# A change to a kernel

A Trainium2 kernel in raw Bass. Each change is traced through the code before it is run; then its result is given, and at the end why.

## The inputs

The reference program's inputs, by name, type and shape:

~~~text
x: float32 [4, 256, 128]
fside_16xSxS_0: float32 [16, 256, 256]
cond_64: float32 [4, 64]
mask_BxS_bk0: bool [4, 256]
mask_BxS_bf1: bool [4, 256]
L0_cond_g_in: float32 [128]
L0_cond_null_attn_bias: float32 [16]
L0_cond_Wq: float32 [128, 1024]
L0_cond_Wkv: float32 [128, 128]
L0_cond_Wo: float32 [1024, 128]
L0_cond_g_out: float32 [128]
L1_cond_g_norm: float32 [128]
L1_cond_Wq: float32 [128, 1024]
L1_cond_Wkv: float32 [128, 128]
L1_cond_q_scale: float32 [64]
L1_cond_k_scale: float32 [64]
L1_cond_null_attn_bias: float32 [16]
L1_cond_w0: float32 [1, 128]
L1_cond_b0: float32 [128]
L1_cond_g0: float32 [128]
L1_cond_w1: float32 [128, 128]
L1_cond_b1: float32 [128]
L1_cond_g1: float32 [128]
L1_cond_w2: float32 [128, 16]
L1_cond_b2: float32 [16]
L1_cond_Wout: float32 [1024, 128]
L1_cond_g_out: float32 [128]
L2_cond_wt: float32 [8, 128]
L2_cond_wg: float32 [8, 64]
L2_cond_w_gate: float32 [8, 128, 64]
L2_cond_w_up: float32 [8, 128, 64]
L2_cond_w_down: float32 [8, 64, 128]
L2_cond_sw_gate: float32 [128, 128]
L2_cond_sw_up: float32 [128, 128]
L2_cond_sw_down: float32 [128, 128]
L3_cond_wt: float32 [8, 128]
L3_cond_wg: float32 [8, 64]
L3_cond_w_gate: float32 [8, 128, 64]
L3_cond_w_up: float32 [8, 128, 64]
L3_cond_w_down: float32 [8, 64, 128]
L3_cond_sw_gate: float32 [128, 128]
L3_cond_sw_up: float32 [128, 128]
L3_cond_sw_down: float32 [128, 128]
~~~

## The kernel

This version passes the check below. Parts that the changes do not touch are left out, as marked.

~~~python
from contextlib import ExitStack
import numpy as np
import concourse.bass as bass
from concourse import mybir
F32 = mybir.dt.float32
F32R = mybir.dt.float32r
U8 = mybir.dt.uint8
ALU = mybir.AluOpType
ACT = mybir.ActivationFunctionType
AX = mybir.AxisListType
P = 128
B, N, D = 4, 256, 128
H, DH = 16, 64
INNER = H * DH
TILES = B * N // P
COLS = (P + 2, 2 * P + 2)
E, M, SM, G = 8, 64, 128, 64
EPS = 1e-5
FAR = 1e30
HEADS = 2 * H
# ... lines 21 to 23 left out
def attention_order():
    at = {}
    def put(step, kind, n):
        at.setdefault(step % HEADS, []).append((kind, n, step >= HEADS))
# ... lines 28 to 30 left out
    for n, (half, first, k) in enumerate(quads):
        put(first + k - 1 + 3, "T", n)
    for half in range(2):
        put(half * H + H - 1 + 4, "Z", half)
    for n, (half, first, k) in enumerate(quads):
        put(first + k - 1 + 5, "V", n)
    put(4, "v", 0)
    for half in range(2):
        last = half * H + H - 1
        put(last + 6, "Y", half)
# ... lines 41 to 66 stand in the diff
        self.kinds = kinds
        self.steady = len(self.items(1))
        assert self.steady % 2 == 0
    def items(self, s):
        return [it for it in turn(s) if it[0] in self.kinds]
    def use(self, s, kind, n, late=False):
        if isinstance(s, int) and (s < 1 or s > LAST - 2):
            before = sum(len(self.items(i)) for i in range(-1, s))
            count = before + self.items(s).index((kind, n, late))
# ... lines 76 to 82 stand in the diff
class Chain:
    def __init__(self, eng, sem):
        self.eng, self.sem, self.base, self.n = eng, sem, 0, 0
    def __call__(self, instruction):
        instruction.then_inc(self.sem, 1)
        self.n += 1
        return instruction
    def settle(self):
        self.eng.wait_ge(self.sem, self.base + self.n)
    def enter(self, iteration, per_iteration):
        self.before, self.per = self.base + self.n, per_iteration
        self.base, self.n = self.before + iteration * per_iteration, 0
    def leave(self, iterations):
        assert self.n == self.per, (self.n, self.per)
        self.base, self.n = self.before + iterations * self.per, 0
# ... lines 98 to 100 left out
def _build(nc, ctx, a, out):
    def sb(name, shape, dt=F32):
        return ctx.enter_context(nc.sbuf_tensor("sb_" + name, shape, dt))
    def sem(name):
        return ctx.enter_context(nc.semaphore(name))
    bank = [ctx.enter_context(nc.psum_tensor(f"bank{i}", [P, 512], F32)) for i in range(8)]
    s_bank, t_bank, o_bank, p_bank = bank[0:2], bank[2:4], bank[4:6], bank[6:8]
    ident = sb("ident", [P, P])
    x_sb = sb("x", [P, TILES, D])
    with ExitStack() as first:
        bias0 = first.enter_context(nc.sbuf_tensor("sb_bias0", [P, H, P], F32))
        bias1 = first.enter_context(nc.sbuf_tensor("sb_bias1", [P, H, N], F32))
    moe = Moe(sb, sem, bank, ident, x_sb)
# ... lines 114 to 116 left out
    def sb(name, shape, dt=F32):
        return attention.enter_context(nc.sbuf_tensor("sb_" + name, shape, dt))
# ... lines 119 to 121 left out
    wo = [sb(f"wo{i}", [P, H // 2, D]) for i in range(2)]
    gain_in = sb("gain_in", [P, 2])
    gain_out = sb("gain_out", [P, 2, D])
    qk_scale = sb("qk_scale", [P, 2, DH])
    k_gain = sb("k_gain", [P, DH])
    null_kv = sb("null_kv", [2, DH])
    null_sq = sb("null_sq", [2, DH])
    null_k = sb("null_k", [2, 2, DH])
    null_split = sb("null_split", [2, 2, 4, DH], F32R)
    null_cols = sb("null_cols", [P, 2, 2, 2], F32R)
    null_s = sb("null_s", [2, 4])
    null_v = sb("null_v", [H, H, DH])
    null_bias = sb("null_bias", [P, 2, H])
    mask_u8 = sb("mask_u8", [P, 2, B, N], U8)
    mask = sb("mask", [P, 2, B, N])
    toep = sb("toep", [P, H, N])
    nb = [sb("nb0", [P, H, COLS[0]]), sb("nb1", [P, H, COLS[1]])]
    minus_half = sb("minus_half", [P, 2 * H + 2])
    stats = sb("stats", [P, 6])
    mv = sb("mv", [P, 2, 2])
    var_e = sb("var_e", [P, 2])
    rstd = sb("rstd", [P, 2])
    out_st = sb("out_st", [P, 6])
# ... lines 145 to 147 left out
    xn = sb("xn", [P, 2, D])
# ... lines 149 to 155 left out
    kv = sb("kv", [P, P])
# ... lines 157 to 171 left out
    ln_sb = sb("ln", [P, 2, D])
    pos_rows = sb("pos_rows", [2, N])
    w0b0 = sb("w0b0", [2, D])
    mlp_rows = sb("mlp_rows", [P, 3, D])
    w1 = sb("w1", [D, D])
# ... lines 177 to 195 stand in the diff
    t_free = [sem("t_free0"), sem("t_free1")]
    p_ready = sem("p_ready")
    p_free = [sem("p_free0"), sem("p_free1")]
    xn_hi, q_hi, k_hi_done = sem("xn_hi"), sem("q_hi"), sem("k_hi_done")
    sq_done, norms_ready, rq_ready = sem("sq_done"), sem("norms_ready"), sem("rq_ready")
# ... lines 201 to 203 left out
    s_ready, masked, probs = sem("s_ready"), sem("masked"), sem("probs")
# ... lines 205 to 210 left out
    attention.close()
    moe.allocate(permanent)
    def wait_apart(eng, waits):
        for which, value in waits:
# ... lines 215 to 229 stand in the diff
        sp.dma_start(bias1[:], a["bias"][:, P:N, :].rearrange("h q k -> q h k")).then_inc(loaded["bias1"], 16)
# ... lines 231 to 237 stand in the diff
                                      ap=[[N + P - 1, P], [P * (N + P), H], [1, N]])).then_inc(toep_loaded, 16)
        sp.wait_ge(nb_ready, B * 8)
        moe.load(sp, a)
# ... lines 241 to 256 stand in the diff
            (qk_scale[:, 0], a["L1_cond_q_scale"].partition_broadcast(P)),
            (qk_scale[:, 1], a["L1_cond_k_scale"].partition_broadcast(P)),
            (null_bias[:, 0], a["L0_cond_null_attn_bias"].partition_broadcast(P)),
# ... lines 260 to 278 stand in the diff
                tile = 2 * s + 2 - n
                if kind in ("xn", "q", "K", "Z", "X"):
                    count, pairs, slot = T_RING.use(s, kind, n, is_late)
                    src = t_bank[slot]
                if kind in ("kv", "q0", "q1"):
                    count, pairs, slot = P_RING.use(s, kind, n, is_late)
                    src = p_bank[slot]
                    lay = layer if n == 1 else next_layer
                before = (s - 1, 0) if n == 1 else (s, 1)
                first = isinstance(s, int) and s < 0
                if kind == "xn":
                    act.wait_ge(t_ready, count + 1)
                    act.activation(xnT_hi[:, n], src[:, 0:P], ACT.Copy).then_inc(xn_hi, 1)
                if kind == "kv":
                    act.wait_ge(p_ready, count + 1)
# ... lines 294 to 296 left out
                    act.activation(kv[:], src[:, 0:P], ACT.Copy).then_inc(kv_copied, 1)
                    act.wait_ge(kv_copied, tile + 1)
                    act.sem_inc(p_free[slot], 1)
                    if lay == 1:
                        if not (isinstance(s, int) and s == B - 1):
                            act.wait_ge(norms_ready, tile - 2 * B)
                        act.activation(sq[:, INNER:], kv[:, 0:DH], ACT.Square).then_inc(sq_done, 1)
                if kind in ("q0", "q1"):
                    c = int(kind[1])
                    act.wait_ge(p_ready, count + 1)
                    if lay == 0:
                        if not first:
                            act.wait_ge(t_ready, T_RING.use(before[0], "q", 4 * before[1] + 3)[0] + 1)
                        act.activation(q_split[:, c * 8:c * 8 + 8, 0], src[:].rearrange("p (h d) -> p h d", d=DH),
# ... lines 311 to 317 stand in the diff
                        act.wait_ge(t_ready, T_RING.use(before[0], "K", before[1])[0] + 1)
                    act.activation(k_split[:, 0:2], kn[:].unsqueeze(1).to_broadcast([P, 2, DH]), ACT.Copy)\
                        .then_inc(k_hi_done, 1)
                    if lay == 1:
                        act.activation(q_split[:, :, 0], qn[:], ACT.Copy).then_inc(q_hi, 1)
                if kind == "q" and n % 2 == 0:
                    act.wait_ge(t_ready, count + 1)
                    act.activation(qT[:, n // 4, 4 * (n % 4):4 * (n % 4) + 4].rearrange("p h q -> p (h q)"), src[:],
                                   ACT.Copy).then_inc(t_free[slot], 1)
                if kind == "K":
                    act.wait_ge(t_ready, count + 1)
                    at = slice(2 + n * P, 2 + n * P + P)
                    act.activation(k_hi[:, at], src[:, 0:P], ACT.Copy).then_inc(k_placed, 1)
                    act.activation(k_lo[:, at], src[:, P:2 * P], ACT.Copy).then_inc(t_free[slot], 1)
                if kind == "v":
# ... lines 333 to 336 left out
                    act.activation(v_sb[:, n], kv[:, DH:P], ACT.Copy).then_inc(v_placed, 1)
                if kind == "S":
                    half, h = divmod(n, H)
                    act.wait_ge(masked, s * HEADS + HEADS + n + 1)
                    act.activation(prob[half][:, h], t_sb[:, n % 4, 0:COLS[half]], ACT.Exp, scale=-1.0,
                                   bias=low[:, n:n + 1], accum_out=total[:, n:n + 1]).then_inc(probs, 1)
                if kind == "Z":
                    act.wait_ge(t_ready, count + 1)
                    act.activation(nullT[:], src[0:H, 0:P], ACT.Copy).then_inc(t_free[slot], 1)
                if kind == "X":
                    act.wait_ge(t_ready, count + 1)
                    act.activation(oT[:, 4 * (n % 2):4 * (n % 2) + 4].rearrange("p h q -> p (h q)"), src[:],
                                   ACT.Copy).then_inc(t_free[slot], 1)
        def place_null(layer):
            if layer == 1:
# ... lines 352 to 359 stand in the diff
        answer(B - 1, 0, 0, 1)
        place_null(1)
        answer(B, 1, 0, 1)
        with act.Fori(B + 1, 2 * B - 1) as s:
            answer(s, 1, 1, 1)
        answer(2 * B - 1, 1, 1, None)
        answer(2 * B, None, 1, None)
# ... lines 367 to 386 stand in the diff
            tile, cols = sources[layer][half]
            hs = slice(4 * g, 4 * g + 4)
            keys = COLS[half] - 2
            pool.tensor_tensor(
                nb[half][:, hs, 2:],
                mask[:, layer, bass.ds(s - layer * B, 1), 0:keys].to_broadcast([P, 4, keys]),
                tile[:, hs, cols], ALU.subtract).then_inc(nb_ready, 1)
        def answer(s, layer, tail_layer, next_layer):
            for kind, n, is_late in turn(s):
                b = s - 1 if is_late else s
                tile = 2 * s + 2 - n
                if kind == "stats":
                    pool.wait_ge(stats_ready, tile + 1)
                    pool.tensor_tensor(rstd[:, n:n + 1], var_e[:, n:n + 1], minus_half[:, 0:1], ALU.pow)\
                        .then_inc(rstd_ready, 1)
# ... lines 402 to 407 stand in the diff
                        .then_inc(out_rstd, 1)
                if kind == "S" and n % 4 == 3 and next_layer is not None and not (isinstance(s, int) and s < 0):
                    half, g = divmod(n // 4, 4)
                    if isinstance(s, int) and s == B - 1 and n == 3:
# ... lines 412 to 418 stand in the diff
        with pool.Fori(1, B - 1) as s:
            answer(s, 0, 0, 0)
        answer(B - 1, 0, 0, 1)
        answer(B, 1, 0, 1)
# ... lines 423 to 425 left out
        answer(2 * B, None, 1, None)
        moe.gpsimd(pool)
    @block.vector
    def _(dve):
# ... lines 430 to 451 stand in the diff
            chain(dve.tensor_copy(w_hi[layer][:], wqkv[:]))
# ... lines 453 to 506 stand in the diff
            dve.wait_ge(masked, (layer * B + 1) * HEADS)
            for half in range(2):
                chain(dve.tensor_scalar(nb[half][:, :, 0], null_bias[:, layer], -1.0, None, ALU.mult))
            chain.settle()
        def answer(s, layer, tail_layer, next_layer):
            for kind, n, is_late in turn(s):
# ... lines 513 to 515 left out
                if kind in ("xn", "q", "T"):
                    count, pairs, slot = T_RING.use(s, kind, n, is_late)
                    src = t_bank[slot]
                if kind in ("q0", "q1", "W"):
                    count, pairs, slot = P_RING.use(s, kind, n, is_late)
                    src = p_bank[slot]
# ... lines 522 to 527 stand in the diff
                    chain(dve.bn_aggr(mv[:, n], stats[:]))
                    chain.settle()
                    dve.tensor_scalar(var_e[:, n:n + 1], mv[:, n, 1:2], EPS, None, ALU.add)\
                        .then_inc(stats_ready, 1)
                if kind == "norm":
                    dve.wait_ge(rstd_ready, tile + 1)
                    dve.tensor_scalar(xn[:, n], x_tile(tile - lay * 2 * B), mv[:, n, 0:1], rstd[:, n:n + 1],
                                      ALU.subtract, ALU.mult).then_inc(xn_ready, 1)
                if kind == "xn":
                    dve.wait_ge(xn_hi, tile + 1)
                    dve.tensor_tensor(xnT_lo[:, n], src[:, 0:P], xnT_hi[:, n].bitcast(F32), ALU.subtract)\
                        .then_inc(t_free[slot], 1)
                if kind in ("q0", "q1") and lay == 0:
                    c = int(kind[1])
                    hs = slice(c * 8, c * 8 + 8)
                    dve.wait_ge(q_hi, tile * 2 + c + 1)
                    dve.tensor_tensor(q_split[:, hs, 1], src[:].rearrange("p (h d) -> p h d", d=DH),
                                      q_split[:, hs, 0].bitcast(F32), ALU.subtract).then_inc(p_free[slot], 1)
                if kind == "sums" and lay == 1:
                    dve.wait_ge(sq_done, (tile - 2 * B) * 3 + 3)
# ... lines 548 to 553 stand in the diff
                        if not first:
                            dve.wait_ge(k_hi_done, tile)
                        dve.tensor_scalar(kn[:], kv[:, 0:DH], -0.125, None, ALU.mult).then_inc(qn_ready, 1)
                    else:
                        dve.wait_ge(rq_ready, tile - 2 * B + 1)
                        dve.wait_ge(k_hi_done, tile)
                        dve.scalar_tensor_tensor(kn[:], kv[:, 0:DH], rq[:, n, H:H + 1],
                                                 k_gain[:], ALU.mult, ALU.mult).then_inc(k_normed, 1)
# ... lines 562 to 564 left out
                        for c in range(2):
                            _, _, slot = P_RING.use(s, f"q{c}", n)
                            hs = slice(c * 8, c * 8 + 8)
                            dve.tensor_tensor(qn[:, hs], p_bank[slot][:].rearrange("p (h d) -> p h d", d=DH),
                                              rq[:, n, hs].unsqueeze(2).to_broadcast([P, 8, DH]), ALU.mult)\
                                .then_inc(p_free[slot], 1)
                        for c in range(2):
                            _, pairs, slot = P_RING.use(s, f"q{c}", n)
# ... lines 573 to 578 stand in the diff
                    if lay == 1:
                        dve.wait_ge(q_hi, 4 * B + tile - 2 * B + 1)
                        dve.tensor_tensor(q_split[:, :, 1], qn[:], q_split[:, :, 0].bitcast(F32), ALU.subtract)\
                            .then_inc(q_split_ready, 1)
                if kind == "q" and n % 2 == 1:
                    dve.wait_ge(t_ready, count + 1)
                    dve.tensor_copy(qT[:, n // 4, 4 * (n % 4):4 * (n % 4) + 4].rearrange("p h q -> p (h q)"), src[:])\
                        .then_inc(t_free[slot], 1)
                if kind == "S":
                    half, h = divmod(n, H)
                    waits = [(s_ready, s * HEADS + n + 1), (probs, s * HEADS + n - 3 + CREDIT)]
                    if first_turn(s) and n < 4:
                        waits.pop()
                    if h % 4 == 0:
                        waits.append((nb_ready, s * 8 + half * 4 + h // 4 + 1))
# ... lines 594 to 602 left out
                if kind == "Y":
                    half = n
                    dve.wait_ge(probs, b * HEADS + half * H + H + CREDIT)
                    hs = slice(half * H, half * H + H)
# ... lines 607 to 614 left out
                if kind == "W":
                    half = n
                    dve.wait_ge(p_ready, count + 1)
                    chain(dve.bn_stats(out_st[:], src[:, 0:D]))
                    wait_apart(dve, [(dve_step, chain.base + chain.n)])
                    chain(dve.bn_aggr(out_mv[:, half], out_st[:]))
# ... lines 621 to 627 stand in the diff
                    dve.wait_ge(p_free[slot], pairs + 1 + CREDIT)
                    lay = tail_layer if is_late else layer
                    chain(dve.tensor_tensor(ln_sb[:, half], ln_sb[:, half], gain_out[:, lay], ALU.mult))
                    chain.settle()
# ... lines 632 to 639 stand in the diff
            answer(s, 0, 0, 0)
        chain.leave(B - 2)
        answer(B - 1, 0, 0, 1)
        null_column(1)
# ... lines 644 to 647 left out
        chain.leave(B - 2)
        answer(2 * B - 1, 1, 1, None)
        answer(2 * B, None, 1, None)
        moe.vector(dve, chain)
# ... lines 652 to 679 stand in the diff
                tile = 2 * s + 2 - n
                lay = layer if n == 1 else next_layer
                if kind in T_RING.kinds:
                    count, pairs, slot = T_RING.use(s, kind, n, is_late)
                    dst = t_bank[slot]
                    if kind == "q":
                        tile, lay = 2 * s + 2 - n // 4, layer if n // 4 == 1 else next_layer
                    pe.wait_ge(t_free[slot], pairs + CREDIT)
                if kind in P_RING.kinds:
# ... lines 689 to 694 stand in the diff
                if kind in ("kv", "q0", "q1"):
                    if kind == "kv":
                        _, pairs, slot = T_RING.use(s, "xn", n)
                        pe.wait_ge(t_free[slot], pairs + 1 + CREDIT)
                        pe.wait_ge(w_staged, lay + 1)
                    start, width = {"q0": (0, 512), "q1": (512, 512), "kv": (INNER, P)}[kind]
                    for i, (lhs, rhs) in enumerate(((xnT_hi, w_hi), (xnT_hi, w_lo), (xnT_lo, w_hi))):
                        ins = pe.matmul(dst[:, 0:width], lhs[:, n], rhs[lay][:, start:start + width],
                                        start=(i == 0), stop=(i == 2))
                    ins.then_inc(p_ready, 1)
                if kind == "q":
                    g = n % 4
                    if lay == 0:
                        _, pairs, slot = P_RING.use(s, f"q{g // 2}", n // 4)
# ... lines 709 to 711 left out
                    for j in range(4):
                        ins = pe.transpose(dst[:, j * P:j * P + P],
                                           q_split[:, 4 * g + j].rearrange("p a d -> p (a d)").bitcast(F32), ident[:])
                    ins.then_inc(t_ready, 1)
                if kind == "K":
                    pe.wait_ge(k_split_ready, tile + 1)
                    for c in range(2):
                        ins = pe.transpose(dst[:, c * P:c * P + P],
# ... lines 720 to 722 left out
                if kind == "S":
                    half, h = divmod(n, H)
                    if h == 0:
                        where, m = (s - 1, 0) if half == 0 else (s, 1)
                        for wanted in (("q", 4 * m + 2), ("q", 4 * m + 3), ("K", m)):
                            _, pairs, slot = T_RING.use(where, *wanted)
# ... lines 729 to 743 left out
                if kind == "V":
                    half, first, k = QUADS[n]
                    where = s - 1 if is_late and not late("T", n) else s
                    _, pairs, slot = T_RING.use(where, "T", n, late("T", n))
# ... lines 748 to 750 left out
                    for j in range(4):
# ... lines 752 to 755 left out
                        ins = pe.matmul(bk[:, (h % 8) * DH:(h % 8) * DH + DH], pT[:, n % 2, j], v_sb[:, kb],
                                        start=(h % 8 == 0 and kb == 0), stop=False, skip_group_check=True)
                    ins.then_inc(v_done, 1)
                if kind == "Z":
                    pe.wait_ge(probs, b * HEADS + n * H + H + CREDIT)
                    pe.transpose(dst[0:H, 0:P], prob[n][:, :, 0], ident[:]).then_inc(t_ready, 1)
                if kind == "Y":
                    where = s - 1 if is_late and not late("Z", n) else s
                    _, pairs, slot = T_RING.use(where, "Z", n, late("Z", n))
                    pe.wait_ge(t_free[slot], pairs + 1 + CREDIT)
# ... lines 766 to 768 left out
                if kind == "X":
                    half, c = divmod(n, 2)
                    pe.wait_ge(o_ready, b * 4 + half * 2 + c + 1 + CREDIT)
                    for j in range(4):
                        ins = pe.transpose(dst[:, j * P:j * P + P], o_sb[:, (4 * c + j) * P:(4 * c + j) * P + P],
                                           ident[:])
# ... lines 775 to 780 stand in the diff
                    for j in range(H // 2):
                        ins = pe.matmul(dst[:, 0:D], oT[:, j], wo[lay][:, j], start=(j == 0),
# ... lines 783 to 788 stand in the diff
            work(s, 0, 0, 0)
        work(B - 1, 0, 0, 1)
        pe.wait_ge(null_placed, 4)
        work(B, 1, 0, 1)
        with pe.Fori(B + 1, 2 * B - 1) as s:
            work(s, 1, 1, 1)
        work(2 * B - 1, 1, 1, None)
# ... lines 796 to 804 stand in the diff
class Moe:
    WEIGHT_WORDS = 2 * (2 * DOWN_TILES * P + DOWN_TILES * D + 2 * E) + B + B * P + EXPERT_TILES * P + E * E
    def __init__(self, sb, sem, bank, ident, x_sb):
        self.bank, self.ident, self.x_sb = bank, ident, x_sb
# ... lines 809 to 816 left out
        self.loaded = sem("moe_loaded")
# ... lines 818 to 863 left out
        bank = self.bank
        for layer in range(2):
# ... lines 866 to 892 left out
        bank, score, red = self.bank, self.score, self.red
# ... lines 894 to 898 left out
        for layer in range(2):
# ... lines 900 to 977 left out
        bank, ident = self.bank, self.ident
        pe.wait_ge(self.attended, 1)
        for layer in range(2):
# ... lines 981 to 1058 left out
    pos_rows = np.ones((2, N), np.float32)
    pos_rows[0] = np.arange(N - 1, -1, -1)
# ... lines 1061 to 1085 left out
~~~

## The check

Each version is built for the chip and then run in the instruction-level simulator with its race detector on. The run must end, and the outputs must be finite and agree with the reference within bounds. A version can fail by a data race, a semaphore race, a deadlock, NaN or inf, wrong values, a read of memory that it has not written, or a refusal by the build. The simulator fills memory that was never written with NaN and refuses most reads of bytes that still belong to an earlier tile.

## Change 1, to the kernel above

~~~diff
--- before.py
+++ after.py
@@ -41,26 +41,34 @@
         put(last + 8, "X", 2 * half)
         put(last + 8, "X", 2 * half + 1)
         put(last + 12, "W", half)
+        put(last + 14, "out", half)
         n, first = 1 - half, half * H
         for step, kind in ((0, "stats"), (1, "norm"), (2, "xn"), (5, "kv"), (6, "q0"), (6, "q1"), (7, "sums"),
-                           (9, "apply")):
+                           (9, "apply"), (10, "split")):
             put(first + step, kind, n)
         for g in range(4):
-            put(first + 10 + g, "q", 4 * n + g)
+            put(first + 10 + (g + 1) // 2 + (g > 1), "q", 4 * n + g)
     put(5, "v", 1)
     put(H - 2, "K", 1)
     put(HEADS - 1, "K", 0)
     return quads, [item for i in range(HEADS) for item in at[i]]
 QUADS, ORDER = attention_order()
-PREPARES = ("stats", "norm", "xn", "kv", "q0", "q1", "sums", "apply", "q", "K")
+PREPARES = ("stats", "norm", "xn", "kv", "q0", "q1", "sums", "apply", "split", "q", "K")
 def prepares_next(item):
     kind, n, late = item
     return kind in PREPARES and (n < 4 if kind == "q" else n == 0) and not late
 LAST = 2 * B
+FIRST_ONLY = {2: ("h", 0), 4: ("hn", 0), 6: ("hs", 0), 7: ("ht", 0), 9: ("h", 1), 11: ("hn", 1), 13: ("hs", 1),
+              14: ("ht", 1), 16: ("table", 0), 20: ("w1", 0)}
 def turn(s):
     if not isinstance(s, int):
         return ORDER
-    return [it for it in ORDER if (prepares_next(it) or s >= 0) and (not it[2] or s > 0) and (it[2] or s < LAST)
+    order = []
+    for it in ORDER:
+        order.append(it)
+        if s == 0 and it[0] == "S" and it[1] in FIRST_ONLY:
+            order.append((*FIRST_ONLY[it[1]], False))
+    return [it for it in order if (prepares_next(it) or s >= 0) and (not it[2] or s > 0) and (it[2] or s < LAST)
             and (not prepares_next(it) or s < LAST - 1)]
 class Ring:
     def __init__(self, kinds):
@@ -76,7 +84,7 @@
             return count, count // 2, count % 2
         c = sum(len(self.items(i)) for i in (-1, 0)) - self.steady + self.items(1).index((kind, n, late))
         return s * self.steady + c, s * (self.steady // 2) + c // 2, c % 2
-T_RING = Ring(("xn", "q", "K", "T", "Z", "X"))
+T_RING = Ring(("xn", "q", "K", "T", "Z", "X", "h", "ht", "table"))
 P_RING = Ring(("kv", "q0", "q1", "W"))
 def late(kind, n):
     return (kind, n, True) in ORDER
@@ -177,19 +185,22 @@
     w2 = sb("w2", [D, H])
     b2 = sb("b2", [H, 1])
     mh = sb("mh", [P, 2, D])
+    mlp_mv = sb("mlp_mv", [P, 2, 2])
+    mlp_var = sb("mlp_var", [P, 2])
+    mlp_r = sb("mlp_r", [P, 2])
     flat = qn[:].rearrange("p h d -> p (h d)")
     me = flat[:, 0:2 * D].rearrange("p (n d) -> p n d", d=D)
     mhT = flat[:, 2 * D:2 * D + N]
     table = sb("table", [H, N + P])
     scratch = nc.dram_tensor("bias_table", [H, P, N + P], F32, kind="Internal").ap()
-    loaded = {n: sem("loaded_" + n) for n in ("start", "mlp", "wqkv0", "wqkv1", "attn", "bias0", "bias1", "moe")}
+    loaded = {n: sem("loaded_" + n) for n in ("x", "start", "wo", "mlp", "wqkv0", "wqkv1", "attn", "bias0", "bias1", "moe")}
     dve_step, act_step, pool_step = sem("dve_step"), sem("act_step"), sem("pool_step")
     w_staged = sem("w_staged")
     consts_ready = sem("consts_ready")
     mlp_pe, mlp_dve, mlp_act, mlp_pool = sem("mlp_pe"), sem("mlp_dve"), sem("mlp_act"), sem("mlp_pool")
     table_stored, toep_loaded, bias_cut = sem("table_stored"), sem("toep_loaded"), sem("bias_cut")
     null_ready, null_T, null_placed = sem("null_ready"), sem("null_T"), sem("null_placed")
-    nb_edges = sem("nb_edges")
+    null_scaled = sem("null_scaled")
     stats_ready, rstd_ready = sem("stats_ready"), sem("rstd_ready")
     xn_ready, xnT_ready = sem("xn_ready"), sem("xnT_ready")
     t_ready = sem("t_ready")
@@ -215,15 +226,12 @@
             eng.wait_ge(which, value)
         eng.sem_inc(passed, 1)
     block = ctx.enter_context(nc.Block())
-    CONSTS = 6
+    CONSTS = 5
     @block.sync
     def _(sp):
         for given_back in (*t_free, *p_free, v_done, probs, o_ready, moe.hidden, moe.added):
             sp.sem_inc(given_back, CREDIT)
-        sp.dma_start(x_sb[:], a["x"].rearrange("(t p) d -> p t d", p=P)).then_inc(loaded["start"], 16)
-        sp.dma_start(ident[:], a["ident"]).then_inc(loaded["start"], 16)
-        sp.dma_start(mask_u8[:, 0], a["mask0"].partition_broadcast(P)).then_inc(loaded["start"], 16)
-        sp.dma_start(mask_u8[:, 1], a["mask1"].partition_broadcast(P)).then_inc(loaded["start"], 16)
+        sp.dma_start(x_sb[:], a["x"].rearrange("(t p) d -> p t d", p=P)).then_inc(loaded["x"], 16)
         sp.dma_start(wqkv[:, 0:INNER], a["L0_cond_Wq"]).then_inc(loaded["wqkv0"], 16)
         sp.dma_start(wqkv[:, INNER:], a["L0_cond_Wkv"]).then_inc(loaded["wqkv0"], 16)
         sp.dma_start(bias0[:], a["bias"][:, 0:P, 0:P].rearrange("h q k -> q h k")).then_inc(loaded["bias0"], 16)
@@ -231,7 +239,8 @@
         sp.wait_ge(w_staged, 1)
         sp.dma_start(wqkv[:, 0:INNER], a["L1_cond_Wq"]).then_inc(loaded["wqkv1"], 16)
         sp.dma_start(wqkv[:, INNER:], a["L1_cond_Wkv"]).then_inc(loaded["wqkv1"], 16)
-        sp.wait_ge(mlp_dve, MLP_DVE_TABLE)
+        _, pairs, slot = T_RING.use(0, "table", 0)
+        sp.wait_ge(t_free[slot], pairs + 1 + CREDIT)
         sp.dma_start(scratch, table[:].unsqueeze(1).to_broadcast([H, P, N + P])).then_inc(table_stored, 16)
         sp.wait_ge(table_stored, 16)
         sp.dma_start(toep[:], bass.AP(tensor=scratch.tensor, offset=P - 1,
@@ -241,16 +250,11 @@
         moe.store(sp, out, stored)
     @block.scalar
     def _(act):
-        act.dma_start(pos_rows[:], a["pos_rows"]).then_inc(loaded["mlp"], 16)
-        act.dma_start(w0b0[0:1, :], a["L1_cond_w0"]).then_inc(loaded["mlp"], 16)
-        act.dma_start(w0b0[1:2, :], a["L1_cond_b0"].rearrange("(o d) -> o d", o=1)).then_inc(loaded["mlp"], 16)
-        for n, name in enumerate(("g0", "g1", "b1")):
-            act.dma_start(mlp_rows[:, n], a["L1_cond_" + name].partition_broadcast(P)).then_inc(loaded["mlp"], 16)
-        act.dma_start(w1[:], a["L1_cond_w1"]).then_inc(loaded["mlp"], 16)
-        act.dma_start(w2[:], a["L1_cond_w2"]).then_inc(loaded["mlp"], 16)
-        act.dma_start(b2[:], a["L1_cond_b2"].rearrange("(h o) -> h o", o=1)).then_inc(loaded["mlp"], 16)
+        act.dma_start(gain_in[:, 0:1], a["L0_cond_g_in"].rearrange("(d o) -> d o", o=1)).then_inc(loaded["start"], 16)
+        act.dma_start(ident[:], a["ident"]).then_inc(loaded["start"], 16)
+        act.dma_start(mask_u8[:, 0], a["mask0"].partition_broadcast(P)).then_inc(loaded["start"], 16)
+        act.dma_start(mask_u8[:, 1], a["mask1"].partition_broadcast(P)).then_inc(loaded["start"], 16)
         loads = [
-            (gain_in[:, 0:1], a["L0_cond_g_in"].rearrange("(d o) -> d o", o=1)),
             (gain_in[:, 1:2], a["L1_cond_g_norm"].rearrange("(d o) -> d o", o=1)),
             (gain_out[:, 0], a["L0_cond_g_out"].partition_broadcast(P)),
             (gain_out[:, 1], a["L1_cond_g_out"].partition_broadcast(P)),
@@ -260,19 +264,20 @@
             (null_bias[:, 1], a["L1_cond_null_attn_bias"].partition_broadcast(P)),
             (null_kv[:], a["null_key_rows"]),
             (null_v[:].rearrange("h a d -> h (a d)"), a["null_v_blocks"]),
-            (wo[0][:], a["L0_cond_Wo"].rearrange("(j p) d -> p j d", p=P)),
-            (wo[1][:], a["L1_cond_Wout"].rearrange("(j p) d -> p j d", p=P)),
         ]
         assert len(loads) == ATTN_LOADS
         for dst, src in loads:
             act.dma_start(dst, src).then_inc(loaded["attn"], 16)
-        for layer in range(2):
-            act.wait_ge(mlp_dve, MLP_DVE_H[layer])
-            act.activation(me, mh[:], ACT.Exp, scale=-1.0).then_inc(mlp_act, 1)
-        act.wait_ge(null_T, 1)
-        act.activation(null_cols[:].rearrange("p l c k -> p (l c k)"), o_bank[0][:, 0:8], ACT.Copy)\
-            .then_inc(act_step, 1)
-        act.wait_ge(act_step, 1)
+        act.dma_start(pos_rows[:], a["pos_rows"]).then_inc(loaded["mlp"], 16)
+        act.dma_start(w0b0[0:1, :], a["L1_cond_w0"]).then_inc(loaded["mlp"], 16)
+        act.dma_start(w0b0[1:2, :], a["L1_cond_b0"].rearrange("(o d) -> o d", o=1)).then_inc(loaded["mlp"], 16)
+        for n, name in enumerate(("g0", "g1", "b1")):
+            act.dma_start(mlp_rows[:, n], a["L1_cond_" + name].partition_broadcast(P)).then_inc(loaded["mlp"], 16)
+        act.dma_start(w1[:], a["L1_cond_w1"]).then_inc(loaded["mlp"], 16)
+        act.dma_start(w2[:], a["L1_cond_w2"]).then_inc(loaded["mlp"], 16)
+        act.dma_start(b2[:], a["L1_cond_b2"].rearrange("(h o) -> h o", o=1)).then_inc(loaded["mlp"], 16)
+        act.dma_start(wo[0][:], a["L0_cond_Wo"].rearrange("(j p) d -> p j d", p=P)).then_inc(loaded["wo"], 16)
+        act.dma_start(wo[1][:], a["L1_cond_Wout"].rearrange("(j p) d -> p j d", p=P)).then_inc(loaded["wo"], 16)
         def answer(s, layer, tail_layer, next_layer):
             for kind, n, is_late in turn(s):
                 b = s - 1 if is_late else s
@@ -311,7 +316,10 @@
                                        ACT.Copy).then_inc(q_hi, 1)
                     else:
                         act.activation(sq[:, c * 512:c * 512 + 512], src[:], ACT.Square).then_inc(sq_done, 1)
-                if kind == "apply":
+                if kind == "hn":
+                    act.wait_ge(mlp_dve, MLP_DVE_H[n])
+                    act.activation(me, mh[:], ACT.Exp, scale=-1.0).then_inc(mlp_act, 1)
+                if kind == "split":
                     lay = layer if n == 1 else next_layer
                     act.wait_ge(qn_ready, tile + 1)
                     if not first:
@@ -352,8 +360,12 @@
                 act.wait_ge(s_ready, B * HEADS)
             act.activation(k_hi[:, 0:2], null_cols[:, layer, 0], ACT.Copy).then_inc(null_placed, 1)
             act.activation(k_lo[:, 0:2], null_cols[:, layer, 1], ACT.Copy).then_inc(null_placed, 1)
+        answer(-1, None, None, 0)
+        act.wait_ge(null_T, 1)
+        act.activation(null_cols[:].rearrange("p l c k -> p (l c k)"), o_bank[0][:, 0:8], ACT.Copy)\
+            .then_inc(act_step, 1)
+        act.wait_ge(act_step, 1)
         place_null(0)
-        answer(-1, None, None, 0)
         answer(0, 0, None, 0)
         with act.Fori(1, B - 1) as s:
             answer(s, 0, 0, 0)
@@ -367,20 +379,7 @@
         moe.scalar(act)
     @block.gpsimd
     def _(pool):
-        fill = -FAR
-        pool.wait_ge(loaded["bias0"], 16)
-        pool.affine_select(out=bias0[:], in_=bias0[:], compare_op=ALU.is_ge, fill=fill, base=0,
-                           pattern=[[0, H], [-1, P]], channel_multiplier=1).then_inc(bias_cut, 1)
-        pool.wait_ge(loaded["bias1"], 16)
-        pool.affine_select(out=bias1[:, :, P:N], in_=bias1[:, :, P:N], compare_op=ALU.is_ge, fill=fill, base=0,
-                           pattern=[[0, H], [-1, P]], channel_multiplier=1).then_inc(bias_cut, 1)
-        pool.wait_ge(bias_cut, 2)
-        pool.wait_ge(consts_ready, CONSTS)
-        for layer in range(2):
-            pool.wait_ge(mlp_dve, MLP_DVE_VAR[layer])
-            pool.tensor_tensor(rstd[:], var_e[:], minus_half[:, 0:2], ALU.pow).then_inc(mlp_pool, 1)
-        pool.wait_ge(null_ready, 1)
-        pool.tensor_tensor(null_s[:, 1:2], null_s[:, 0:1], minus_half[0:2, 0:1], ALU.pow).then_inc(mlp_pool, 1)
+        pool.wait_ge(consts_ready, 1)
         sources = (((bias0, slice(0, P)), (bias1, slice(0, N))), ((toep, slice(P, N)), (toep, slice(0, N))))
         def cut(s, layer, half, g):
             wait_apart(pool, [(masked, s * HEADS + half * H + 4 * g + 4)])
@@ -402,6 +401,9 @@
                 if kind == "sums" and (layer if n == 1 else next_layer) == 1:
                     pool.wait_ge(norms_ready, tile - 2 * B + 1)
                     pool.tensor_tensor(rq[:, n], ss[:, n], minus_half[:, 0:H + 1], ALU.pow).then_inc(rq_ready, 1)
+                if kind == "h":
+                    pool.wait_ge(mlp_dve, MLP_DVE_VAR[n])
+                    pool.tensor_tensor(mlp_r[:], mlp_var[:], minus_half[:, 0:2], ALU.pow).then_inc(mlp_pool, 1)
                 if kind == "W":
                     pool.wait_ge(out_stats, b * 2 + n + 1)
                     pool.tensor_tensor(out_r[:, n:n + 1], out_var[:, n:n + 1], minus_half[:, 0:1], ALU.pow)\
@@ -412,7 +414,15 @@
                         pool.wait_ge(toep_loaded, 16)
                     cut(s + 1, next_layer, half, g)
         answer(-1, None, None, 0)
-        for half in range(2):
+        pool.wait_ge(null_ready, 1)
+        pool.tensor_tensor(null_s[:, 1:2], null_s[:, 0:1], minus_half[0:2, 0:1], ALU.pow).then_inc(null_scaled, 1)
+        pool.wait_ge(consts_ready, CONSTS)
+        for half, tile in enumerate((bias0, bias1)):
+            pool.wait_ge(loaded[f"bias{half}"], 16)
+            pool.affine_select(out=tile[:, :, half * P:half * P + P], in_=tile[:, :, half * P:half * P + P],
+                               compare_op=ALU.is_ge, fill=-FAR, base=0, pattern=[[0, H], [-1, P]],
+                               channel_multiplier=1).then_inc(bias_cut, 1)
+            pool.wait_ge(bias_cut, half + 1)
             for g in range(4):
                 cut(0, 0, half, g)
         answer(0, 0, None, 0)
@@ -430,22 +440,23 @@
         chain = Chain(dve, dve_step)
         dve.memset(minus_half[:], -0.5).then_inc(consts_ready, 1)
         dve.memset(table[:], -FAR).then_inc(masked, HEADS)
-        dve.memset(nb[0][:], FAR).then_inc(consts_ready, 1)
-        dve.memset(nb[1][:], FAR).then_inc(consts_ready, 1)
-        dve.wait_ge(loaded["start"], 64)
-        for layer in range(2):
-            dve.tensor_scalar(mask[:, layer], mask_u8[:, layer], -FAR, FAR, ALU.mult, ALU.add)\
-                .then_inc(consts_ready, 1)
-        dve.wait_ge(loaded["attn"], 16 * ATTN_LOADS)
-        chain(dve.tensor_tensor(k_gain[:], qk_scale[:, 0], qk_scale[:, 1], ALU.mult))
-        chain.settle()
-        dve.tensor_scalar(k_gain[:], k_gain[:], -8.0, None, ALU.mult).then_inc(consts_ready, 1)
-        chain(dve.tensor_tensor(null_sq[:], null_kv[:], null_kv[:], ALU.mult))
-        chain.settle()
-        chain(dve.tensor_reduce(null_s[:, 0:1], null_sq[:], AX.X, ALU.add))
-        chain.settle()
-        dve.tensor_scalar(null_s[:, 0:1], null_s[:, 0:1], 1e-24, None, ALU.max).then_inc(null_ready, 1)
+        dve.memset(nb[0][:, :, 0:2], FAR).then_inc(consts_ready, 1)
+        dve.memset(nb[1][:, :, 0:2], FAR).then_inc(consts_ready, 1)
+        def null_norm():
+            dve.wait_ge(loaded["attn"], 16 * ATTN_LOADS)
+            chain(dve.tensor_tensor(k_gain[:], qk_scale[:, 0], qk_scale[:, 1], ALU.mult))
+            chain.settle()
+            chain(dve.tensor_scalar(k_gain[:], k_gain[:], -8.0, None, ALU.mult))
+            chain(dve.tensor_tensor(null_sq[:], null_kv[:], null_kv[:], ALU.mult))
+            chain.settle()
+            chain(dve.tensor_reduce(null_s[:, 0:1], null_sq[:], AX.X, ALU.add))
+            chain.settle()
+            dve.tensor_scalar(null_s[:, 0:1], null_s[:, 0:1], 1e-24, None, ALU.max).then_inc(null_ready, 1)
         def split_weights(layer):
+            if layer == 0:
+                dve.wait_ge(loaded["start"], 64)
+            else:
+                dve.wait_ge(loaded["attn"], 16 * ATTN_LOADS)
             dve.wait_ge(loaded[f"wqkv{layer}"], 32)
             chain(dve.tensor_scalar(wqkv[:], wqkv[:], gain_in[:, layer:layer + 1], None, ALU.mult))
             chain.settle()
@@ -453,54 +464,22 @@
             chain.settle()
             dve.tensor_tensor(w_lo[layer][:], wqkv[:], w_hi[layer][:].bitcast(F32), ALU.subtract)\
                 .then_inc(w_staged, 1)
-        def layer_norm_stats(src, half, signal):
-            chain(dve.bn_stats(stats[:], src))
-            wait_apart(dve, [(dve_step, chain.base + chain.n)])
-            chain(dve.bn_aggr(mv[:, half], stats[:]))
-            chain.settle()
-            dve.tensor_scalar(var_e[:, half:half + 1], mv[:, half, 1:2], EPS, None, ALU.add).then_inc(signal, 1)
-        split_weights(0)
-        psum_h = [bank[2 + n][:, 0:D] for n in range(2)]
-        for layer in range(2):
-            dve.wait_ge(mlp_pe, MLP_PE_H[layer])
-            if layer == 1:
-                dve.wait_ge(loaded["mlp"], 16 * 9)
-                for n in range(2):
-                    chain(dve.tensor_tensor(mh[:, n], psum_h[n], mlp_rows[:, 2], ALU.add))
-                chain.settle()
-            for n in range(2):
-                layer_norm_stats(psum_h[n] if layer == 0 else mh[:, n], n, mlp_dve)
-            dve.wait_ge(mlp_pool, layer + 1)
-            if layer == 0:
-                dve.wait_ge(loaded["mlp"], 16 * 9)
-            for n in range(2):
-                chain(dve.tensor_scalar(mh[:, n], psum_h[n] if layer == 0 else mh[:, n], mv[:, n, 0:1],
-                                        rstd[:, n:n + 1], ALU.subtract, ALU.mult))
-            chain.settle()
-            dve.tensor_tensor(mh[:], mh[:], mlp_rows[:, layer].unsqueeze(1).to_broadcast([P, 2, D]), ALU.mult)\
-                .then_inc(mlp_dve, 1)
-            dve.wait_ge(mlp_act, layer + 1)
-            chain(dve.tensor_scalar(me, me, 1.0, None, ALU.add))
-            chain.settle()
-            chain(dve.reciprocal(me, me))
-            chain.settle()
-            dve.tensor_tensor(mh[:], mh[:], me, ALU.mult).then_inc(mlp_dve, 1)
-            dve.wait_ge(mlp_pe, MLP_PE_T[layer])
-            dve.tensor_copy(mhT, bank[4][:, 0:N]).then_inc(mlp_dve, 1)
-        dve.wait_ge(mlp_pe, MLP_PE_TABLE)
-        dve.wait_ge(masked, HEADS)
-        dve.tensor_scalar(table[:, 0:N], bank[5][0:H, 0:N], b2[:], None, ALU.add).then_inc(mlp_dve, 1)
-        split_weights(1)
-        chain(dve.tensor_scalar(null_k[:, 0], null_kv[:], -0.125, None, ALU.mult))
-        dve.wait_ge(mlp_pool, 3)
-        dve.wait_ge(consts_ready, CONSTS)
-        chain(dve.scalar_tensor_tensor(null_k[:, 1], null_kv[:], null_s[:, 1:2], k_gain[0:2], ALU.mult, ALU.mult))
-        chain.settle()
-        twice = null_k[:].unsqueeze(2).to_broadcast([2, 2, 2, DH])
-        chain(dve.tensor_copy(null_split[:, :, 0:2], twice))
-        chain.settle()
-        dve.tensor_tensor(null_split[:, :, 2:4], twice, null_split[:, :, 0:2].bitcast(F32), ALU.subtract)\
-            .then_inc(null_ready, 1)
+        def null_rows():
+            chain(dve.tensor_scalar(null_k[:, 0], null_kv[:], -0.125, None, ALU.mult))
+            dve.wait_ge(null_scaled, 1)
+            chain(dve.scalar_tensor_tensor(null_k[:, 1], null_kv[:], null_s[:, 1:2], k_gain[0:2], ALU.mult,
+                                           ALU.mult))
+            chain.settle()
+            twice = null_k[:].unsqueeze(2).to_broadcast([2, 2, 2, DH])
+            chain(dve.tensor_copy(null_split[:, :, 0:2], twice))
+            chain.settle()
+            dve.tensor_tensor(null_split[:, :, 2:4], twice, null_split[:, :, 0:2].bitcast(F32), ALU.subtract)\
+                .then_inc(null_ready, 1)
+        def masks():
+            dve.wait_ge(loaded["start"], 64)
+            for layer in range(2):
+                dve.tensor_scalar(mask[:, layer], mask_u8[:, layer], -FAR, FAR, ALU.mult, ALU.add)\
+                    .then_inc(consts_ready, 1)
         def x_tile(index):
             return x_sb[:, bass.ds(index, 1), :].rearrange("p a d -> p (a d)")
         def null_column(layer):
@@ -522,6 +501,7 @@
                 before = (s - 1, 0) if n == 1 else (s, 1)
                 first = isinstance(s, int) and s < 0
                 if kind == "stats":
+                    dve.wait_ge(loaded["x"], 16)
                     x_t = x_tile(tile - lay * 2 * B)
                     chain(dve.bn_stats(stats[:], x_t))
                     wait_apart(dve, [(dve_step, chain.base + chain.n)])
@@ -548,6 +528,51 @@
                     chain(dve.tensor_reduce(ss[:, n], sq[:].rearrange("p (h d) -> p h d", d=DH), AX.X, ALU.add))
                     chain.settle()
                     dve.tensor_scalar(ss[:, n], ss[:, n], 1e-24, None, ALU.max).then_inc(norms_ready, 1)
+                if kind == "h":
+                    dve.wait_ge(loaded["mlp"], 16 * 9)
+                    dve.wait_ge(t_ready, T_RING.use(s, kind, n)[0] + 1)
+                    pairs, slot = T_RING.use(s, kind, n)[1:]
+                    flat_h = mh[:].rearrange("p n d -> p (n d)")
+                    if n == 0:
+                        dve.tensor_copy(flat_h, t_bank[slot][:, 0:2 * D]).then_inc(t_free[slot], 1)
+                    else:
+                        dve.tensor_tensor(mh[:], t_bank[slot][:, 0:2 * D].rearrange("p (n d) -> p n d", d=D),
+                                          mlp_rows[:, 2].unsqueeze(1).to_broadcast([P, 2, D]), ALU.add)\
+                            .then_inc(t_free[slot], 1)
+                    dve.wait_ge(t_free[slot], pairs + 1 + CREDIT)
+                    for c in range(2):
+                        chain(dve.bn_stats(out_st[:], mh[:, c]))
+                        chain.settle()
+                        chain(dve.bn_aggr(mlp_mv[:, c], out_st[:]))
+                        chain.settle()
+                    dve.tensor_scalar(mlp_var[:], mlp_mv[:, :, 1], EPS, None, ALU.add).then_inc(mlp_dve, 1)
+                if kind == "hn":
+                    dve.wait_ge(mlp_pool, n + 1)
+                    for c in range(2):
+                        chain(dve.tensor_scalar(mh[:, c], mh[:, c], mlp_mv[:, c, 0:1], mlp_r[:, c:c + 1],
+                                                ALU.subtract, ALU.mult))
+                    chain.settle()
+                    dve.tensor_tensor(mh[:], mh[:], mlp_rows[:, n].unsqueeze(1).to_broadcast([P, 2, D]), ALU.mult)\
+                        .then_inc(mlp_dve, 1)
+                if kind == "hs":
+                    dve.wait_ge(mlp_act, n + 1)
+                    chain(dve.tensor_scalar(me, me, 1.0, None, ALU.add))
+                    chain.settle()
+                    chain(dve.reciprocal(me, me))
+                    chain.settle()
+                    dve.tensor_tensor(mh[:], mh[:], me, ALU.mult).then_inc(mlp_dve, 1)
+                if kind == "ht":
+                    count, _, slot = T_RING.use(s, kind, n)
+                    dve.wait_ge(t_ready, count + 1)
+                    dve.tensor_copy(mhT, t_bank[slot][:, 0:N]).then_inc(t_free[slot], 1)
+                if kind == "table":
+                    count, _, slot = T_RING.use(s, kind, n)
+                    dve.wait_ge(t_ready, count + 1)
+                    dve.wait_ge(masked, HEADS)
+                    dve.tensor_scalar(table[:, 0:N], t_bank[slot][0:H, 0:N], b2[:], None, ALU.add)\
+                        .then_inc(t_free[slot], 1)
+                if kind == "w1":
+                    split_weights(1)
                 if kind == "apply":
                     if lay == 0:
                         dve.wait_ge(kv_copied, tile + 1)
@@ -573,6 +598,7 @@
                             dve.wait_ge(p_free[slot], pairs + 1 + CREDIT)
                         dve.wait_ge(k_normed, tile - 2 * B + 1)
                         dve.sem_inc(qn_ready, 1)
+                if kind == "split":
                     dve.wait_ge(k_hi_done, tile + 1)
                     dve.tensor_tensor(k_split[:, 2:4], kn[:].unsqueeze(1).to_broadcast([P, 2, DH]),
                                       k_split[:, 0:2].bitcast(F32), ALU.subtract).then_inc(k_split_ready, 1)
@@ -621,7 +647,10 @@
                     chain.settle()
                     dve.tensor_scalar(out_var[:, half:half + 1], out_mv[:, half, 1:2], EPS, None, ALU.add)\
                         .then_inc(out_stats, 1)
-                if kind == "W":
+                if kind == "out":
+                    half = n
+                    _, pairs, slot = P_RING.use(s, "W", half, is_late)
+                    src = p_bank[slot]
                     dve.wait_ge(out_rstd, b * 2 + half + 1)
                     dve.tensor_scalar(ln_sb[:, half], src[:, 0:D], out_mv[:, half, 0:1], out_r[:, half:half + 1],
                                       ALU.subtract, ALU.mult).then_inc(p_free[slot], 1)
@@ -632,8 +661,12 @@
                     x_t = x_tile(2 * b + half - lay * 2 * B)
                     chain(dve.tensor_tensor(x_t, x_t, ln_sb[:, half], ALU.add))
                     chain.settle()
+        split_weights(0)
+        answer(-1, None, None, 0)
+        masks()
+        null_norm()
+        null_rows()
         null_column(0)
-        answer(-1, None, None, 0)
         answer(0, 0, None, 0)
         with dve.Fori(1, B - 1) as s:
             chain.enter(s - 1, DVE_CHAIN[0])
@@ -652,28 +685,6 @@
     @block.tensor
     def _(pe):
         pe.wait_ge(loaded["start"], 64)
-        pe.wait_ge(loaded["mlp"], 16 * 9)
-        for n in range(2):
-            pe.matmul(bank[2 + n][:, 0:D], pos_rows[:, n * P:n * P + P], w0b0[:], start=True, stop=True)\
-                .then_inc(mlp_pe, 1)
-        for layer in range(2):
-            pe.wait_ge(mlp_dve, MLP_DVE_SILU[layer])
-            for n in range(2):
-                pe.transpose(bank[4][:, n * P:n * P + P], mh[:, n], ident[:]).then_inc(mlp_pe, 1)
-            pe.wait_ge(mlp_dve, MLP_DVE_T[layer])
-            if layer == 0:
-                for n in range(2):
-                    pe.matmul(bank[2 + n][:, 0:D], mhT[:, n * P:n * P + P], w1[:], start=True, stop=True)\
-                        .then_inc(mlp_pe, 1)
-            else:
-                pe.matmul(bank[5][0:H, 0:N], w2[:], mhT, start=True, stop=True).then_inc(mlp_pe, 1)
-        pe.wait_ge(null_ready, 2)
-        for layer in range(2):
-            for c in range(2):
-                ins = pe.transpose(o_bank[0][:, 4 * layer + 2 * c:4 * layer + 2 * c + 2],
-                                   null_split[:, layer, 2 * c:2 * c + 2].rearrange("p a d -> p (a d)").bitcast(F32),
-                                   ident[0:2, 0:2])
-        ins.then_inc(null_T, 1)
         def work(s, layer, tail_layer, next_layer):
             for kind, n, is_late in turn(s):
                 b = s - 1 if is_late else s
@@ -689,6 +700,25 @@
                     count, pairs, slot = P_RING.use(s, kind, n, is_late)
                     dst = p_bank[slot]
                     pe.wait_ge(p_free[slot], pairs + CREDIT)
+                if kind == "h":
+                    pe.wait_ge(loaded["mlp"], 16 * 9)
+                    for c in range(2):
+                        lhs, rhs = (pos_rows[:, c * P:c * P + P], w0b0[:]) if n == 0 else \
+                            (mhT[:, c * P:c * P + P], w1[:])
+                        if n == 1:
+                            _, pairs, copied = T_RING.use(s, "ht", 0)
+                            pe.wait_ge(t_free[copied], pairs + 1 + CREDIT)
+                        ins = pe.matmul(dst[:, c * D:c * D + D], lhs, rhs, start=True, stop=True)
+                    ins.then_inc(t_ready, 1)
+                if kind == "ht":
+                    pe.wait_ge(mlp_dve, MLP_DVE_SILU[n])
+                    for c in range(2):
+                        ins = pe.transpose(dst[:, c * P:c * P + P], mh[:, c], ident[:])
+                    ins.then_inc(t_ready, 1)
+                if kind == "table":
+                    _, pairs, copied = T_RING.use(s, "ht", 1)
+                    pe.wait_ge(t_free[copied], pairs + 1 + CREDIT)
+                    pe.matmul(dst[0:H, 0:N], w2[:], mhT, start=True, stop=True).then_inc(t_ready, 1)
                 if kind == "xn":
                     pe.wait_ge(xn_ready, tile + 1)
                     pe.transpose(dst[:, 0:P], xn[:, n], ident[:]).then_inc(t_ready, 1)
@@ -775,6 +805,7 @@
                     ins.then_inc(t_ready, 1)
                 if kind == "W":
                     lay = tail_layer if is_late else layer
+                    pe.wait_ge(loaded["wo"], 32)
                     for c in range(2):
                         _, pairs, slot = T_RING.use(s, "X", 2 * n + c, is_late)
                         pe.wait_ge(t_free[slot], pairs + 1 + CREDIT)
@@ -783,6 +814,13 @@
                                         stop=(j == H // 2 - 1))
                     ins.then_inc(p_ready, 1)
         work(-1, None, None, 0)
+        pe.wait_ge(null_ready, 2)
+        for layer in range(2):
+            for c in range(2):
+                ins = pe.transpose(o_bank[0][:, 4 * layer + 2 * c:4 * layer + 2 * c + 2],
+                                   null_split[:, layer, 2 * c:2 * c + 2].rearrange("p a d -> p (a d)").bitcast(F32),
+                                   ident[0:2, 0:2])
+        ins.then_inc(null_T, 1)
         pe.wait_ge(null_placed, 2)
         work(0, 0, None, 0)
         with pe.Fori(1, B - 1) as s:
@@ -796,9 +834,8 @@
         work(2 * B, None, 1, None)
         moe.tensor(pe)
 CREDIT = 1
-ATTN_LOADS = 12
-MLP_DVE_VAR, MLP_DVE_H, MLP_DVE_SILU, MLP_DVE_T, MLP_DVE_TABLE = (2, 7), (3, 8), (4, 9), (5, 10), 11
-MLP_PE_H, MLP_PE_T, MLP_PE_TABLE = (2, 6), (4, 8), 9
+ATTN_LOADS = 9
+MLP_DVE_VAR, MLP_DVE_H, MLP_DVE_SILU = (1, 4), (2, 5), (3, 6)
 DVE_CHAIN = (14, 16)
 def first_turn(s):
     return isinstance(s, int) and s == 0
~~~

### Trace

**Step 1. The hunks, in order.**
- Schedule: new "out" (last+14) and "split" (first+10); q steps rewritten; FIRST_ONLY items added to turn 0.
- T_RING gains h, ht, table.
- New mlp_mv, mlp_var, mlp_r; new semaphores loaded["x"], loaded["wo"], null_scaled; nb_edges dropped.
- CONSTS 6 to 5; sp loads only x first, and waits on t_free for the table.
- ACT: loads regrouped; hn, split; null_cols after answer(-1).
- Pool: start-up reordered; h; bias cut in a loop.
- DVE: null_norm, null_rows, masks, h/hn/hs/ht/table/w1, split, out; order changed.
- PE: MLP moved to turn items; null transposes moved after work(-1); wait on wo.
- Constants: ATTN_LOADS 9, new MLP_DVE tuples.

**Step 2. Schedule arithmetic.** For g = 0..3, `10 + (g + 1) // 2 + (g > 1)` gives 10, 11, 12, 13, the old values. "split" at first+10 is put before the q loop, so it precedes q 0 in its step. "W" half 0 sits at 27 and "out" at 29, both not late; half 1 gives 43 and 45, both late. Therefore `P_RING.use(s, "W", half, is_late)` finds its tuple in every turn, including turn 2B.

**Step 3. Does the ring count survive five extra T items in turn 0?** `items(1)` has none of them, so steady is unchanged and even. For s from 1 to 2B - 1 the count is len(-1)+len(0)+(s-1)*steady+index. A symbolic s-1 at the first trip (s = 1) evaluates the formula for turn 0, counting back from that turn's end. Such a lookup names q 2 or q 3 (steps 28 and 29), K 0 (step 31), or a late item's T. FIRST_ONLY ends after S 20, and its T users after S 16; late items sit at early steps. The tail of turn 0 equals a steady tail, so the lookups agree. An odd c is handled: steady is even, so s*steady//2 + c//2 and c%2 are exact.

**Step 4. Load counts.** "start" has gain_in 0, ident, mask0, mask1: 64. "attn" has gain_in 1, gain_out ×2, qk_scale ×2, null_bias ×2, null_kv, null_v: 9. "mlp" is 1+2+3+3 = 9, and "wo" gives 32. Readers: split_weights(0) waits start 64, split_weights(1) waits attn, stats waits x 16, and W waits `loaded["wo"], 32`. Each total matches and requires every load of its group.

**Step 5. Start-up order, as a possible deadlock.** DVE runs split_weights(0), answer(-1), masks, null_norm, null_rows. In answer(-1) it needs rstd from Pool; Pool only waits `consts_ready, 1`, which the first memset gives. PE enters work(-1) after start 64; ACT enters after issuing its DMAs. No item of turn -1 touches null data. Afterwards null_norm raises null_ready to 1, Pool answers with null_scaled, null_rows raises 2, PE transposes and raises null_T, ACT copies and places two columns, PE passes `null_placed, 2`. The chain has no backward edge.

**Step 6. consts_ready.** Increments come from minus_half, nb0, nb1 and two masks: 5, all on DVE. VectorE's queue is strict FIFO, per the Trainium skill's PSUM page, so the first increment is minus_half's. Pool waits for all 5 before any cut. k_gain left the count, but only DVE reads it, after null_norm's settles.

**Step 7. Is nb fully written before S reads it?** The memset now covers columns 0:2; cut writes `nb[half][:, hs, 2:]`, and widths 130 and 258 are thereby covered. S waits nb_ready, which follows consts_ready 5. Column 0 is rewritten by null_column after the memset on the same engine. The removed `wait_ge(consts_ready, CONSTS)` on DVE once stood between them. The order now comes through null_rows' `wait_ge(null_scaled, 1)`: Pool's pow waits for null_ready, raised on completion of a DVE instruction queued after those memsets and after masks. That holds given in-order completion on DVE; a detector that does not credit it is the residual risk.

**Step 8. Bias cuts.** half 0 takes columns 0:128 of bias0, half 1 columns 128:256 of bias1. Each waits its load, then `bias_cut, half + 1`. cut(0, ...) asks masked for at most 32, given by the table memset. No wrong region appears.

**Step 9. MLP in turn 0.** mlp_dve steps: h0 1, hn0 2, hs0 3, h1 4, hn1 5, hs1 6, matching (1,4), (2,5), (3,6).
- h0: PE writes two disjoint halves of t_bank columns 0:256, each with start; clearing bits leaves data, and nothing accumulates. DVE copies after t_ready, then waits its own t_free before bn_stats.
- hn: Pool's pow on mlp_var raises mlp_pool, DVE normalises, ACT exponentiates after mlp_dve 2.
- hs waits mlp_act; ht's transposes wait mlp_dve 3; h1 waits ht0's t_free before reading mhT.
- Second pass: mh is overwritten at h1 after DVE saw ht0's t_ready; mhT at ht1 after h1's t_ready; mlp_r after mlp_dve 4, behind hn0's reads; mlp_var after mlp_pool 1.
Each reuse has a wait between reader and writer.

**Step 10. Do me and mhT, views of qn, collide with attention?** qn is written in apply for layer 1, first reached at turn B-1; turn 0 is layer 0 throughout and writes only kn. kn's declaration is left out, so an alias cannot be excluded by sight; its printed use is as its own [P, DH] tensor. out_st is shared by h and W, both on DVE with chained waits.

**Step 11. Global order.** All engines walk the same list. At h0 Pool waits mlp_dve 1, produced at DVE's same item; at hn0 DVE waits Pool's earlier item; ACT waits DVE's same item; hs waits ACT's earlier item. PE's ht comes after hs. Ring slots are freed in list order, so PE's `t_free[slot], pairs + CREDIT` always looks back.

**Step 12. Table.** DVE's write waits `masked, HEADS`, then raises t_free at pairs+1+CREDIT, which sp awaits. That semaphore cannot reach the value sooner, since each reuse by PE waits for the previous release. Toep is wanted at turn B-1; w1 raises w_staged to 2 in turn 0, before layer 1's kv.

**Step 13. apply and split apart.** ACT waits `qn_ready, tile + 1` in split and DVE then waits k_hi_done tile+1; the next apply's kn write waits `k_hi_done, tile`. For layer 1, q_split_ready is raised before PE's q 0 in the list. Between W and out, src stays in its bank because p_free is raised only in out; the next kv on that slot lies further on. Chained instructions per loop trip are unchanged in number: two stay in W, the rest moved to out, so DVE_CHAIN needs no edit.

**Step 14. Forecast.** No failing place was found. The riskiest new access is the MLP's use of qn's bytes in the middle of turn 0, closed by qn being written only for layer 1; next is nb column 0, closed by the null_scaled round trip. The version is expected to pass, with unseen declarations and detector strictness as the doubt.

Verdict before the run: it passes the check (chance of passing: 77 in 100).

### Result

The version passed the check.

## Why change 1 passed

A near version deadlocked:

~~~text
DeadlockException: Deadlock detected!
simulate(): machine quiescent with 26 timeline(s) still parked — deadlock:
  core 0 I-125: parked on SemWait { wait: SyncWait { sync_type: semaphore, id: 145, ant_name: Some("null_T"), wait_mode: sem_ge_imm, wait_value: Some(1), wait_reg: None }, receive_overhead_ns: 8 }
  core 0 I-1268: parked on SemWait { wait: SyncWait { sync_type: semaphore, id: 144, ant_name: Some("null_ready"), wait_mode: sem_ge_imm, wait_value: Some(1), wait_reg: None }, receive_overhead_ns: 35 }
[cut]
~~~

From that version to this one:

~~~diff
--- before.py
+++ after.py
@@ -279,8 +279,4 @@
         act.dma_start(wo[0][:], a["L0_cond_Wo"].rearrange("(j p) d -> p j d", p=P)).then_inc(loaded["wo"], 16)
         act.dma_start(wo[1][:], a["L1_cond_Wout"].rearrange("(j p) d -> p j d", p=P)).then_inc(loaded["wo"], 16)
-        act.wait_ge(null_T, 1)
-        act.activation(null_cols[:].rearrange("p l c k -> p (l c k)"), o_bank[0][:, 0:8], ACT.Copy)\
-            .then_inc(act_step, 1)
-        act.wait_ge(act_step, 1)
         def answer(s, layer, tail_layer, next_layer):
             for kind, n, is_late in turn(s):
@@ -365,6 +361,10 @@
             act.activation(k_hi[:, 0:2], null_cols[:, layer, 0], ACT.Copy).then_inc(null_placed, 1)
             act.activation(k_lo[:, 0:2], null_cols[:, layer, 1], ACT.Copy).then_inc(null_placed, 1)
+        answer(-1, None, None, 0)
+        act.wait_ge(null_T, 1)
+        act.activation(null_cols[:].rearrange("p l c k -> p (l c k)"), o_bank[0][:, 0:8], ACT.Copy)\
+            .then_inc(act_step, 1)
+        act.wait_ge(act_step, 1)
         place_null(0)
-        answer(-1, None, None, 0)
         answer(0, 0, None, 0)
         with act.Fori(1, B - 1) as s:
@@ -381,6 +381,4 @@
     def _(pool):
         pool.wait_ge(consts_ready, 1)
-        pool.wait_ge(null_ready, 1)
-        pool.tensor_tensor(null_s[:, 1:2], null_s[:, 0:1], minus_half[0:2, 0:1], ALU.pow).then_inc(null_scaled, 1)
         sources = (((bias0, slice(0, P)), (bias1, slice(0, N))), ((toep, slice(P, N)), (toep, slice(0, N))))
         def cut(s, layer, half, g):
@@ -417,4 +415,6 @@
                     cut(s + 1, next_layer, half, g)
         answer(-1, None, None, 0)
+        pool.wait_ge(null_ready, 1)
+        pool.tensor_tensor(null_s[:, 1:2], null_s[:, 0:1], minus_half[0:2, 0:1], ALU.pow).then_inc(null_scaled, 1)
         pool.wait_ge(consts_ready, CONSTS)
         for half, tile in enumerate((bias0, bias1)):
~~~

The riskiest place is start-up, where the null-key work now meets turn -1. DVE runs `answer(-1, None, None, 0)` before `null_norm()`, and PE runs `work(-1, None, None, 0)` before `pe.wait_ge(null_ready, 2)`. So nothing that feeds turn -1 may wait for null data. What keeps this right is the place of `pool.wait_ge(null_ready, 1)` and `act.wait_ge(null_T, 1)`: both stand after `answer(-1, None, None, 0)`.

In the near version both stood before it. Pool, parked on null_ready 1, never raised rstd_ready. DVE's "norm" then stopped at `dve.wait_ge(rstd_ready, tile + 1)` and never reached `null_norm()`, the source of null_ready. That is one closed cycle. ACT on null_T forms a second: PE's null transposes come after work(-1), whose projections depend on xnT_hi, copied by ACT in its own turn -1. The two printed parks, I-125 on null_T and I-1268 on null_ready 1, are those two lines, likely on ACT and Pool. The other parked timelines are cut.

The rule comes from the code: each engine's stream runs its waits in order, so a wait must not precede work that its producer needs. In this version the chain null_ready 1, null_scaled, null_ready 2, null_T, null_placed 2 runs forward only.

On a chip. No chip run of this version is shown, and a pass in the simulator leaves that open.

The trace in hindsight. The forecast was right. Step 5 decided it: it walked the start-up on DVE, Pool, PE and ACT and found no backward edge, which is what the near version lacked. Step 13 has one false detail: "the next kv on that slot lies further on". From turn 0's "W" on, no kv follows a W on the same slot. Turn 0's W is P count 9, and slot 1 is next taken by count 11, a q0; turn 1's late W is 13, followed by 15, again q0. The conclusion stands, as "out" comes two steps after W and before that q0. The pass settles, for the simulator, step 7's doubt about crediting DVE order for nb column 0, and step 10's doubt, which rested on the left-out declaration of kn.

To carry over. When set-up work is moved behind the first turn on some engines, check every other engine's waits for that set-up: each must stand after the work of its own part of that turn that its producer needs, or the turn's producer is parked behind its own consumer.
